# A change to a kernel

A Trainium2 kernel in raw Bass. Each change is traced through the code before it is run; then its result is given, and at the end why.

## The inputs

The reference program's inputs, by name, type and shape:

~~~text
L0_attn_x: float32 [4, 512, 128]
L0_attn_Wq: float32 [128, 128]
L0_attn_bq: float32 [128]
L0_attn_Wk: float32 [128, 128]
L0_attn_bk: float32 [128]
L0_attn_Wv: float32 [128, 128]
L0_attn_bv: float32 [128]
L0_attn_Wo: float32 [128, 128]
L0_attn_bo: float32 [128]
L0_ffn_W_r: float32 [128, 128]
L0_ffn_W_k: float32 [128, 128]
L0_ffn_W_v: float32 [128, 128]
L0_ffn_mu_r: float32 [128]
L0_ffn_mu_k: float32 [128]
L0_c: float32 [4, 128]
L0_wmod: float32 [128, 768]
~~~

## The kernel

This version passes the check below. Lines that stand in the diff are not repeated here, as marked.

~~~python
from contextlib import ExitStack
import numpy as np
import concourse.bass as bass
from concourse import mybir
F32 = mybir.dt.float32
BF16 = mybir.dt.bfloat16
ACT = mybir.ActivationFunctionType
ALU = mybir.AluOpType
AX = mybir.AxisListType
P = 128
EPS = 1e-5
GATE_FLOOR = 0.25
MASKED = -1e30
ONES = float(np.array([0x3F803F80], np.uint32).view(np.float32)[0])
def adaln_block(nc, x, Wq, bq, Wk, bk, Wv, bv, Wo, bo, W_r, W_k, W_v, mu_r, mu_k, c, wmod, out):
    B, S, E = x.shape
    D = 8
    NT = S // P
    BLK = 64
    NB = S // BLK
    REACH = P // BLK
    WIN = 2 * REACH + 1
    PAIRS = E // D // 2
    GP = 4
    NG = PAIRS // GP
# ... lines 26 to 32 stand in the diff
    ctx = ExitStack()
    with ctx:
        def sb(name, shape, dt=F32):
            return ctx.enter_context(nc.sbuf_tensor(name, shape, dt))
        def sem(name):
            return ctx.enter_context(nc.semaphore(name))
        pe, dve, act, pool, sp = nc.tensor, nc.vector, nc.scalar, nc.gpsimd, nc.sync
        s_pe, s_dve, s_act, s_pool = sem("s_pe"), sem("s_dve"), sem("s_act"), sem("s_pool")
        count, seen = {}, {}
        def done(instruction, semaphore, by=1):
            instruction.then_inc(semaphore, by)
            count[id(semaphore)] = count.get(id(semaphore), 0) + by
            return semaphore, count[id(semaphore)]
        def wait(engine, *events):
            for event in events:
                if event is None:
                    continue
                semaphore, value = event
                key = (id(engine), id(semaphore))
                if seen.get(key, 0) < value:
                    engine.wait_ge(semaphore, value)
                    seen[key] = value
        def by_pe(i):
            return done(i, s_pe)
        def by_dve(i):
            return done(i, s_dve)
        def by_act(i):
            return done(i, s_act)
        def by_pool(i):
            return done(i, s_pool)
        pool_start = [0]
        def pool_from(partition):
            if pool_start[0] != partition:
                wait(pool, (s_pool, count[id(s_pool)]))
                pool_start[0] = partition
        xt = sb("xt", [P, B * NT, E])
        w_in = sb("w_in", [P, 7, E])
        wqk = sb("wqk", [P, 2, E])
        wT = sb("wT", [P, 3, E])
        wo_gated = sb("wo_gated", [P, B, E])
        wv_gated = sb("wv_gated", [P, B, E])
        wmod_sb = sb("wmod_sb", [P, 6 * E])
        cols = sb("cols", [P, 5])
        bq_scaled = sb("bq_scaled", [P, 1])
        bo_row = sb("bo_row", [1, E])
        ones_row = sb("ones_row", [1, P])
        c_sb = sb("c_sb", [B, E])
        c_tmp = sb("c_tmp", [B, 3, E])
        siluT = sb("siluT", [P, B])
        silu_wide = sb("silu_wide", [P, B, P])
        modT = sb("modT", [P, 4, B])
        gates = sb("gates", [P, B, 2, E])
        bo_gated = sb("bo_gated", [P, B, E])
        identF = sb("identF", [P, P])
        identB = sb("identB", [P, P], BF16)
        band = sb("band", [P, 4, BLK], BF16)
        half = sb("half", [P, NT])
        warm = sb("warm", [P, 1])
        stats = sb("stats", [P, NT, 6])
        mean_var = sb("mean_var", [P, NT, 2])
        var_eps = sb("var_eps", [P, NT])
        rstd = sb("rstd", [P, NT])
        xn = sb("xn", [P, NT, E])
        hT = sb("hT", [P, S])
        qk32 = sb("qk32", [P, 2, S])
        qk_rest = sb("qk_rest", [P, 2, S])
        qk_parts = sb("qk_parts", [P, 2, PARTS, S], BF16)
        q_ops = [sb(f"q_ops{b}", [P, PAIRS, S], BF16) for b in range(B)]
        k_ops = [sb(f"k_ops{b}", [P, 2, PAIRS, S], BF16) for b in range(KBUF)]
        vals = [sb(f"vals{b}", [P, NB, PAIRS, VW]) for b in range(KBUF)]
# ... lines 103 to 108 stand in the diff
        sums_T = sb("sums_T", [P, 2, S])
        inv = sb("inv", [P, 2, NT, 2 * GP])
        o_tok = sb("o_tok", [P, NT, E])
        o_T = sb("o_T", [P, S])
        h2 = sb("h2", [P, 1 + S])
        h2_diff = sb("h2_diff", [P, S])
        mixed = sb("mixed", [P, 2, S])
        gate_r = sb("gate_r", [P, NT, E])
        k_relu = sb("k_relu", [P, S])
        k_sq = sb("k_sq", [P, S])
        y2 = sb("y2", [P, NT, E])
        ps_work = ctx.enter_context(nc.psum_tensor("ps_work", [P, 2, 2, 512], F32))
        ps_exp = ctx.enter_context(nc.psum_tensor("ps_exp", [P, 3, 512], F32))
        ps_sum = ctx.enter_context(nc.psum_tensor("ps_sum", [P, 512], F32))
        s_x = [sem(f"s_x{b}") for b in range(B)]
# ... lines 124 to 129 stand in the diff
        c_in = done(act.dma_start(c_sb[:, :], c), s_c, 16)
        x_in = {0: load_x(0)}
        wmod_in = done(act.dma_start(wmod_sb[:, :], wmod), s_wmod, 16)
        for n, w in enumerate((Wq, Wk, Wv)):
            qkv_in = done(sp.dma_start(w_in[:, n, :], w), s_qkv, 16)
        with nc.allow_non_contiguous_dma(reason="bias columns, 128 elements each"):
            for n, v in enumerate((bq, bk)):
                for m in range(2):
                    small = done(act.dma_start(cols[BLK * m:BLK * (m + 1), n:n + 1],
                                               v.rearrange("(p m d) -> m d p", m=2, d=D)[m]), s_small, 16)
            for n, v in enumerate((bv, mu_r, mu_k)):
                small = done(sp.dma_start(cols[:, 2 + n:3 + n], v.rearrange("(p a) -> p a", a=1)), s_small, 16)
        small = done(sp.dma_start(bo_row[:, :], bo.rearrange("(a d) -> a d", a=1)), s_small, 16)
        for b in range(1, B):
            x_in[b] = load_x(b)
# ... lines 145 to 155 stand in the diff
            wait(pool, e)
            for m in range(2):
                pool_from(BLK * m)
# ... lines 159 to 172 stand in the diff
            by_pool(pool.affine_select(out=band[rows, 1, :], in_=band[rows, 1, :], compare_op=ALU.is_ge, fill=MASKED,
                                       base=0, pattern=[[1, BLK]], channel_multiplier=-1))
# ... lines 175 to 186 stand in the diff
        identB_ok = by_dve(dve.tensor_copy(identB[:, :], identF[:, :]))
        slot_free = [(), ()]
        turn = [0]
        def slot():
            n = turn[0] % 2
# ... lines 192 to 197 stand in the diff
        e = by_dve(dve.tensor_scalar(c_tmp[:, 1, :], c_tmp[:, 0, :], 1.0, None, ALU.add))
        wait(dve, e)
        e = by_dve(dve.reciprocal(c_tmp[:, 2, :], c_tmp[:, 1, :]))
        wait(dve, e, c_in)
        silu_ok = by_dve(dve.tensor_tensor(c_tmp[:, 0, :], c_tmp[:, 2, :], c_sb[:, :], ALU.mult))
        n, ps = slot()
        wait(pe, silu_ok, identF_ok)
        e = by_pe(pe.transpose(ps[:, 0, 0:B], c_tmp[:, 0, :], identF[0:B, 0:B]))
        wait(dve, e)
        siluT_ok = by_dve(dve.tensor_copy(siluT[:, :], ps[:, 0, 0:B]))
        slot_free[n] = (siluT_ok,)
        wait(dve, siluT_ok)
        wide_ok = by_dve(dve.tensor_copy(silu_wide[:, :, :], siluT[:, :].unsqueeze(2).to_broadcast([P, B, P])))
        n, ps = slot()
        wait(pe, siluT_ok, wmod_in)
        for k, j in enumerate((0, 1, 3, 4)):
            e = by_pe(pe.matmul(ps[:, 0, k * B:(k + 1) * B], wmod_sb[:, j * E:(j + 1) * E], siluT[:, :],
                                start=True, stop=True))
        mod_ps = ps[:, 0, 0:4 * B].rearrange("p (k b) -> p k b", k=4)
        wait(dve, e)
        by_dve(dve.tensor_copy(modT[:, 0::2, :], mod_ps[:, 0::2, :]))
        modT_ok = by_dve(dve.tensor_scalar(modT[:, 1::2, :], mod_ps[:, 1::2, :], 1.0, None, ALU.add))
        slot_free[n] = (modT_ok,)
        wait(dve, qkv_in)
        for k in range(2):
            for m in range(2):
                wqk_ok = by_dve(dve.tensor_copy(
                    wqk[:, k, BLK * m:BLK * (m + 1)].rearrange("c (d p) -> c d p", d=D),
# ... lines 226 to 297 stand in the diff
            wait(act, e, modT_ok, last.get("hT"))
            hT_ok = by_act(act.activation(hT[:, :], ps[:, 0, :], ACT.Identity, bias=modT[:, 0, b:b + 1],
                                          scale=modT[:, 1, b:b + 1]))
            slot_free[n] = (hT_ok,)
            yield
            n, ps = slot()
# ... lines 304 to 331 stand in the diff
                for m in range(2):
                    eV = by_pe(pe.matmul(ps[BLK * m:BLK * (m + 1), 0, BLK * i:BLK * (i + 1)],
                                         hT[:, BLK * i:BLK * (i + 1)],
                                         w_in[:, 2, :].rearrange("c (p m d) -> c m p d", m=2, d=D)[:, m, :, :],
                                         start=True, stop=True))
            last["hT"] = eV
            wait(act, eV, vals_ok[b % KBUF], last.get(("vals", b % KBUF)))
            wait(dve, eV, vals_ok[b % KBUF], last.get(("vals", b % KBUF)))
            for m, eng in ((0, act), (1, dve)):
                dst = vals[b % KBUF][BLK * m:BLK * (m + 1), :, :, 16 * m:16 * m + D]
                src = ps[BLK * m:BLK * (m + 1), 0, :].rearrange("p (i h d) -> p i h d", i=NB, d=D)
                if m == 0:
                    v0 = by_act(act.copy(dst, src))
                else:
                    v1 = by_dve(dve.tensor_copy(dst, src))
            wait(dve, v0)
# ... lines 348 to 361 stand in the diff
            lo, hi = max(i - REACH, 0), min(i + REACH + 1, NB)
            return lo, hi, BLK * (lo - i + REACH), BLK * (hi - i + REACH)
        def max_scores(n, u):
            b, g = divmod(n, NG)
            pp, i2 = divmod(u, NB // 2)
            pair = GP * g + pp
            i = 2 * i2
            w0 = REACH - i - 1 if i < REACH else 0
            w1 = NB - i + REACH - 1 if i + 1 >= NB - REACH else WIN - 1
# ... lines 371 to 377 stand in the diff
                                start=True, stop=False, skip_group_check=True))
            for m in range(2):
                for j in range(2):
                    lo, hi, c0, c1 = window(i + j)
                    e = by_pe(pe.matmul(ps[BLK * j:BLK * (j + 1), m, c0:c1], q_ops[b][:, pair, BLK * (i + j):BLK * (i + j + 1)],
                                        k_ops[b % KBUF][:, m, pair, BLK * lo:BLK * hi], start=False, stop=True,
                                        skip_group_check=True))
            wait(dve, e, last.get(("neg_max", n % 2)))
            e = by_dve(dve.tensor_reduce(neg_max[:, n % 2, :, pp, i2], ps[:, :, BLK * w0:BLK * (w1 + 1)], AX.X, ALU.max,
                                         negate=True))
            slot_free[k] = (e,)
            return e
        def place_maxima(n, e):
            b, g = divmod(n, NG)
            nm = neg_max[:, n % 2, :, :, :].rearrange("p m a i -> p m (a i)")
            wait(dve, e, last.get("max_parts"))
            e = by_dve(dve.tensor_copy(max_parts[:, :, 0, :], nm))
            wait(dve, e)
            e = by_dve(dve.tensor_tensor(max_rest[:, :, :], nm, max_parts[:, :, 0, :], ALU.subtract))
            last[("neg_max", n % 2)] = e
            wait(dve, e)
            e = by_dve(dve.tensor_copy(max_parts[:, :, 1, :], max_rest[:, :, :]))
            wait(dve, e)
            e = by_dve(dve.tensor_tensor(max_parts[:, :, 2, :], max_rest[:, :, :], max_parts[:, :, 1, :], ALU.subtract))
            yield
            k, ps = slot()
            wait(pe, e)
            psb = ps[0:PARTS * GP * NB, 0, 0:P // 2].bitcast(BF16)
            e = by_pe(pe.transpose(psb, max_parts[:, :, :, :].rearrange("p m a i -> p (m a i)"), identB[:, :]))
            last["max_parts"] = e
            wait(act, e, maxima_in.get(n - 2))
# ... lines 409 to 418 stand in the diff
        probs_free = {}
        probs_in = {}
        def exp_scores(s, pp):
            n, i = divmod(s, NB)
            b, g = divmod(n, NG)
            pair = GP * g + pp
            lo, hi, c0, c1 = window(i)
# ... lines 426 to 451 stand in the diff
            lo, hi, c0, c1 = window(i)
            wait(pe, probs_in[s], *vals_in[b])
            if i == 0:
                wait(pe, last.get("ps_sum"))
            for pp in range(GP):
                e = by_pe(pe.matmul(ps_sum[VW * pp:VW * (pp + 1), BLK * lo:BLK * hi], vals[b % KBUF][:, i, GP * g + pp, :],
                                    probs[:, s % RING, pp, c0:c1], start=(i == 0), stop=(i == NB - 1),
                                    skip_group_check=True))
            probs_free[s] = last[("vals", b % KBUF)] = e
            if i == NB - 1:
                wait(act, e, last.get(("sums_T", n % 2)))
                last["ps_sum"] = by_act(act.copy(sums_T[:, n % 2, :], ps_sum[:, :]))
                return last["ps_sum"]
        def normalise(n, e):
            b, g = divmod(n, NG)
            k, ps, e = transposed(e, lambda t: sums_T[:, n % 2, t * P:(t + 1) * P])
            last[("sums_T", n % 2)] = e
            sums = ps[:, 0, :].rearrange("p (t h w) -> p t h w", t=NT, w=16)
            wait(dve, e, last.get("o_tok") if g == 0 else None)
            e = by_dve(dve.reciprocal(inv[:, n % 2, :, :], sums[:, :, :, D]))
            wait(dve, e)
            dst = o_tok[:, :, :].rearrange("p t (g h d) -> p t g h d", g=NG, d=D)[:, :, g, :, :]
            e = by_dve(dve.tensor_tensor(dst, sums[:, :, :, 0:D],
                                         inv[:, n % 2, :, :].unsqueeze(3).to_broadcast([P, NT, 2 * GP, D]), ALU.mult))
            slot_free[k] = (e,)
            normalised[n] = e
            yield
        normalised = {}
        def finish(b):
            xb = xt[:, NT * b:NT * (b + 1), :]
            n, ps, e = transposed(normalised[NG * b + NG - 1], lambda t: o_tok[:, t, :])
            last["o_tok"] = e
            wait(act, e, last.get("o_T"), small)
            e = by_act(act.activation(o_T[:, :], ps[:, 0, :], ACT.Identity, bias=cols[:, 2:3]))
            slot_free[n] = (e,)
            yield
            n, ps = slot()
            wait(pe, e, gated["w"])
            for t in range(NT):
                by_pe(pe.matmul(ps[:, 0, t * P:(t + 1) * P], ones_row[:, :], bo_gated[0:1, b, :], start=True, stop=False))
                e = by_pe(pe.matmul(ps[:, 0, t * P:(t + 1) * P], o_T[:, t * P:(t + 1) * P], wo_gated[:, b, :],
                                    start=False, stop=True))
            last["o_T"] = e
            wait(dve, e)
            e = by_dve(dve.tensor_tensor(xb, ps[:, 0, :].rearrange("p (t e) -> p t e", t=NT), xb, ALU.add))
            slot_free[n] = (e,)
            wait(dve, e)
            x1_ok = e
            xn_ok = layer_norm(b)
            yield
            n, ps, e = transposed(xn_ok, lambda t: xn[:, t, :])
            last["xn"] = e
            wait(act, e, h2_zero, last.get("h2"))
            h2_ok = by_act(act.activation(h2[:, 1:1 + S], ps[:, 0, :], ACT.Identity, bias=modT[:, 2, b:b + 1],
                                          scale=modT[:, 3, b:b + 1]))
            slot_free[n] = (h2_ok,)
            wait(pool, h2_ok, last.get("h2_diff"))
            pool_from(0)
            e = by_pool(pool.tensor_tensor(h2_diff[:, :], h2[:, 1:1 + S], h2[:, 0:S], ALU.subtract))
            yield
            wait(dve, e, small, last.get("mixed"))
            for k in range(2):
                mix_ok = by_dve(dve.scalar_tensor_tensor(mixed[:, k, :], h2_diff[:, :], cols[:, 3 + k:4 + k], h2[:, 0:S],
                                                         ALU.mult, ALU.add))
            last["h2"] = last["h2_diff"] = mix_ok
            yield
            n, ps = slot()
            wait(pe, mix_ok, gated["w"])
            for t in range(NT):
                by_pe(pe.matmul(ps[:, 0, t * P:(t + 1) * P], mixed[:, 0, t * P:(t + 1) * P], wT[:, 0, :],
                                start=True, stop=True))
            e = by_pe(pe.matmul(ps[:, 1, :], wT[:, 1, :], mixed[:, 1, :], start=True, stop=True))
            last["mixed"] = e
            wait(act, e, last.get("gate_r"), last.get("k_relu"))
            by_act(act.activation(gate_r[:, :, :].rearrange("p t e -> p (t e)"), ps[:, 0, :], ACT.Tanh, scale=0.5))
            e = by_act(act.activation(k_relu[:, :], ps[:, 1, :], ACT.Relu))
            slot_free[n] = (e,)
            wait(act, e, last.get("k_sq"))
            ksq_ok = by_act(act.square(k_sq[:, :], k_relu[:, :]))
            last["k_relu"] = ksq_ok
            yield
            n, ps = slot()
            wait(pe, ksq_ok)
            for t in range(NT):
                e = by_pe(pe.matmul(ps[:, 0, t * P:(t + 1) * P], k_sq[:, t * P:(t + 1) * P], wv_gated[:, b, :],
                                    start=True, stop=True))
            last["k_sq"] = e
            wait(dve, e, last.get("y2"))
            e = by_dve(dve.scalar_tensor_tensor(y2[:, :, :].rearrange("p t e -> p (t e)"),
                                                gate_r[:, :, :].rearrange("p t e -> p (t e)"), 1.0, ps[:, 0, :],
                                                ALU.add, ALU.mult))
            slot_free[n] = (e,)
            last["gate_r"] = e
            wait(pool, e, x1_ok)
            pool_from(0)
            e = by_pool(pool.tensor_tensor(xb, xb, y2[:, :, :], ALU.add))
            last["y2"] = e
            wait(sp, e)
            stored[0] = done(sp.dma_start(out[b].rearrange("(t p) e -> p t e", p=P), xb), s_out, 16)
            yield
        stored = [None]
        def run(steps):
            for _ in steps:
                pass
        LEAD = 4
        UNITS = GP * NB // 2
        NGROUPS = B * NG
        PREPARE = NB - 2
        run(prepare(0))
        max_done = {}
        def max_step(q):
            n, u = divmod(q, UNITS)
            if n >= NGROUPS:
                return
            e = max_scores(n, u)
            if u == UNITS - 1:
                placing.append(place_maxima(n, e))
        def clear(b):
# ... lines 570 to 582 stand in the diff
        def step(queue):
            if queue and next(queue[0], "end") == "end":
                queue.pop(0)
        placing = []
        run(clear(1))
        for q in range(UNITS):
            max_step(q)
        run(placing.pop(0))
        run(prepare(1))
        for q in range(UNITS, UNITS + 2 * LEAD):
            max_step(q)
        tasks = [gates_and_gated_weights()]
        clears = [clear(2), clear(3)]
        finished = []
        for s in range(STEPS + 1):
            n, i = divmod(s, NB)
            q = UNITS + 2 * (s + LEAD)
            e = None
            for pp in range(GP):
                if s < STEPS:
                    e = exp_scores(s, pp)
# ... lines 604 to 610 stand in the diff
                if e is not None:
                    m = (s - 1) // NB
                    finished.append((m, e))
            if finished and (i == 2 or s == STEPS):
                m, e = finished.pop(0)
                run(normalise(m, e))
                if m % NG == NG - 1:
                    tasks.append(finish(m // NG))
            if s % (NG * NB) == PREPARE and s // (NG * NB) + 2 < B:
                tasks.append(prepare(s // (NG * NB) + 2))
            step(tasks)
            step(clears)
        for t in tasks:
            run(t)
        wait(sp, stored[0])
_INS = ['L0_attn_x', 'L0_attn_Wq', 'L0_attn_bq', 'L0_attn_Wk', 'L0_attn_bk', 'L0_attn_Wv', 'L0_attn_bv',
        'L0_attn_Wo', 'L0_attn_bo', 'L0_ffn_W_r', 'L0_ffn_W_k', 'L0_ffn_W_v', 'L0_ffn_mu_r', 'L0_ffn_mu_k',
        'L0_c', 'L0_wmod']
def kernel(**inputs):
    import numpy as _np
    import concourse.bacc as _bacc
    from concourse import mybir as _mybir
    from concourse.bass_utils import run_bass_kernel_spmd as _run
    nc = _bacc.Bacc("TRN2", target_bir_lowering=False, num_devices=1)
    arrays, args = {}, []
    for name in _INS:
        a = _np.ascontiguousarray(inputs[name])
        arrays[f"in_{name}_dram"] = a
        args.append(nc.dram_tensor(f"in_{name}_dram", a.shape, _mybir.dt.from_np(a.dtype), kind="ExternalInput").ap())
    shape = inputs['L0_attn_x'].shape
    args.append(nc.dram_tensor("out_0_dram", shape, _mybir.dt.float32, kind="ExternalOutput").ap())
    adaln_block(nc, *args)
    r = _run(nc, [arrays], core_ids=[0])
    return r.results[0]["out_0_dram"]
~~~

## The check

Each version is built for the chip and then run in the instruction-level simulator with its race detector on. The run must end, and the outputs must be finite and agree with the reference within bounds. A version can fail by a data race, a semaphore race, a deadlock, NaN or inf, wrong values, a read of memory that it has not written, or a refusal by the build. The simulator fills memory that was never written with NaN and refuses most reads of bytes that still belong to an earlier tile. The race detector takes semaphore waits and drains, with what follows from them, as order. Queue order serves between TensorE's matmuls and transposes, except in the row-tile case below; on another engine it does not order a compute instruction's write after an earlier compute instruction's read, whatever the distance. It also counts as data races, when nothing orders them, two engines on one PSUM bank and 32-partition quadrant, reads included; two matmuls from different row tiles of one tiling mode into one bank and quadrant; and two Pool instructions in which different Q7 cores both read or both write the same 16 partitions, the cores being counted from each operand's start partition. A wait on an engine's compute instruction covers its earlier compute instructions. Most reads of SBUF or PSUM bytes last written under another tensor's name are refused, padding included.

## Change 1, to the kernel above

~~~diff
--- before.py
+++ after.py
@@ -26,7 +26,8 @@
     STEPS = B * NG * NB
     PARTS = 3
     PRODUCTS = [(0, 0), (0, 1), (1, 0), (1, 1), (0, 2), (2, 0)]
-    ROWS = len(PRODUCTS) * D
+    ROWS = len(PRODUCTS) * 2 * D
+    MAX_ROWS = 2 * PARTS
     KBUF = 3
     VW = 32
     assert E == P and S % P == 0 and NG * GP == PAIRS and GP * VW == P
@@ -103,6 +104,7 @@
         neg_max = sb("neg_max", [P, 2, 2, GP, NB // 2])
         max_rest = sb("max_rest", [P, 2, GP * NB // 2])
         max_parts = sb("max_parts", [P, 2, PARTS, GP * NB // 2], BF16)
+        max_ones = sb("max_ones", [MAX_ROWS, 2, S], BF16)
         max_rows = sb("max_rows", [2 * PARTS * GP * NB // 2, 2, P], BF16)
         RING = 4
         probs = sb("probs", [P, RING, GP, WIN * BLK])
@@ -124,6 +126,8 @@
         s_c, s_wmod, s_qkv, s_mix, s_small, s_out = (sem(n) for n in ("s_c", "s_wmod", "s_qkv", "s_mix", "s_small", "s_out"))
         s_q = [sem(f"s_q{b}") for b in range(B)]
         s_k = [sem(f"s_k{b}") for b in range(B)]
+        s_k_second = sem("s_k_second")
+        s_ones = [sem(f"s_ones{b}") for b in range(KBUF)]
         s_max = [sem(f"s_max{n}") for n in range(B * NG)]
         def load_x(b):
             return done(sp.dma_start(xt[:, NT * b:NT * (b + 1), :], x[b].rearrange("(t p) e -> p t e", p=P)), s_x[b], 16)
@@ -145,11 +149,20 @@
             if b == 1:
                 for n, w in enumerate((Wo, W_r, W_k, W_v)):
                     mix_in = done(sp.dma_start(w_in[:, 3 + n, :], w), s_mix, 16)
-        q_clear, k_clear, vals_ok = {}, {}, {}
+        q_clear, k_clear, vals_ok, ones_in = {}, {}, {}, {}
         def words(t):
             return t.rearrange("p a s -> p (a s)").bitcast(F32)
         def clear_q(b):
             q_clear[b] = by_pool(pool.memset(words(q_ops[b][:, :, :]), 0.0))
+        def clear_k(b):
+            for m in range(2):
+                k_clear[b] = by_pool(pool.memset(words(k_ops[b][:, m, :, :]), 0.0))
+        def load_ones(b):
+            wait(sp, k_clear[b], max_ones_ok)
+            for m in range(2):
+                ones_in[b] = done(sp.dma_start(k_ops[b][ROWS:ROWS + MAX_ROWS, m, :, :],
+                                               max_ones[:, m, :].unsqueeze(1).to_broadcast([MAX_ROWS, PAIRS, S])),
+                                  s_ones[b], 16)
         def clear_vals(b):
             pool_from(0)
             e = by_pool(pool.memset(vals[b][:, :, :, :], 0.0))
@@ -159,14 +172,14 @@
                 vals_ok[b] = by_pool(pool.memset(vals[b][BLK * m:BLK * (m + 1), :, :, 16 * m + D:16 * m + D + 1], 1.0))
         half_ok = by_pool(pool.memset(half[:, :], -0.5))
         by_pool(pool.memset(identF[:, :], 0.0))
+        max_ones_set = by_pool(pool.memset(max_ones[:, :, :], 1.0))
         zeroed = by_pool(pool.memset(band[:, :, :], 0.0))
         wait(pool, zeroed)
         pool_from(0)
         identF_ok = by_pool(pool.affine_select(out=identF[:, :], in_=identF[:, :], compare_op=ALU.not_equal, fill=1.0,
                                                base=0, pattern=[[-1, P]], channel_multiplier=1))
         clear_q(0)
-        h0, h1 = slice(0, BLK), slice(BLK, P)
-        by_pool(pool.memset(words(k_ops[0][h0, 1, :, :]), 0.0))
+        clear_k(0)
         for m in range(2):
             rows = slice(BLK * m, BLK * (m + 1))
             pool_from(BLK * m)
@@ -175,12 +188,17 @@
             by_pool(pool.affine_select(out=band[rows, 2, :], in_=band[rows, 2, :], compare_op=ALU.is_ge,
                                        fill=MASKED, base=0, pattern=[[-1, BLK]], channel_multiplier=1))
             band_ok = by_pool(pool.memset(band[rows, 3 * m, :], MASKED))
-        k_clear[0] = by_pool(pool.memset(words(k_ops[0][h1, 0, :, :]), 0.0))
+        pool_from(0)
+        wait(pool, max_ones_set)
+        for m in range(2):
+            sign = 1 if m else -1
+            max_ones_ok = by_pool(pool.affine_select(
+                out=max_ones[:, m, :], in_=max_ones[:, m, :], compare_op=ALU.is_ge, fill=0.0,
+                base=-PARTS if m else PARTS - 1, pattern=[[0, S]], channel_multiplier=sign))
+        load_ones(0)
         clear_vals(0)
         wait(act, half_ok)
         by_act(act.activation(warm[:, :], half[:, 0:1], ACT.Exp))
-        by_dve(dve.memset(words(k_ops[0][h0, 0, :, :]), ONES))
-        k_clear_dve = by_dve(dve.memset(words(k_ops[0][h1, 1, :, :]), ONES))
         ones_set = by_dve(dve.memset(ones_row[:, :], 1.0))
         h2_zero = by_dve(dve.memset(h2[:, 0:1], 0.0))
         wait(dve, identF_ok)
@@ -192,6 +210,71 @@
             turn[0] += 1
             wait(pe, *slot_free[n])
             return n, ps_work[:, n, :, :]
+        def gates_and_gated_weights():
+            n, ps = slot()
+            wait(pe, wide_ok)
+            for b in range(B):
+                e = by_pe(pe.matmul(ps[:, b // 2, (b % 2) * 2 * E:(b % 2 + 1) * 2 * E],
+                                    silu_wide[:, b, :],
+                                    wmod_sb[:, :].rearrange("p (k e) -> p k e", k=6)[:, 2::3, :], start=True, stop=True))
+            raw = ps[:, :, :].rearrange("p a f -> p (a f)")
+            wait(dve, e)
+            gate_sign, gate_size = (t[:, :, :].rearrange("p k s -> p (k s)") for t in (mixed, sums_T))
+            gates_flat = gates[:, :, :, :].rearrange("p b k e -> p (b k e)")
+            e = by_dve(dve.tensor_scalar(gate_sign, raw, 0.0, 0.5, ALU.is_ge, ALU.subtract))
+            wait(dve, e)
+            e = by_dve(dve.scalar_tensor_tensor(gate_size, gate_sign, 2.0, raw, ALU.mult, ALU.mult))
+            slot_free[n] = (e,)
+            wait(dve, e)
+            gates_ok = by_dve(dve.scalar_tensor_tensor(gates_flat, gate_size, GATE_FLOOR, gate_sign,
+                                                       ALU.max, ALU.mult))
+            last["mixed"] = last["sums_T", 0] = last["sums_T", 1] = gates_ok
+            yield
+            n, ps = slot()
+            wait(pe, ones_set, small, mix_in)
+            e = by_pe(pe.matmul(ps[:, 0, 0:E], ones_row[:, :], bo_row[:, :], start=True, stop=True))
+            for k in range(3):
+                eT = by_pe(pe.transpose(ps[:, 1, k * E:(k + 1) * E], w_in[:, 4 + k, :], identF[:, :]))
+            wait(dve, e, eT, gates_ok, mix_in)
+            by_dve(dve.scalar_tensor_tensor(bo_gated[:, :, :], gates[:, :, 0, :], 2.0,
+                                            ps[:, 0, 0:E].unsqueeze(1).to_broadcast([P, B, E]), ALU.mult, ALU.mult))
+            e = by_dve(dve.tensor_copy(wT[:, :, :], ps[:, 1, 0:3 * E].rearrange("p (k e) -> p k e", k=3)))
+            slot_free[n] = (e,)
+            wait(dve, e)
+            by_dve(dve.scalar_tensor_tensor(wo_gated[:, :, :], gates[:, :, 0, :], 2.0,
+                                            w_in[:, 3, :].unsqueeze(1).to_broadcast([P, B, E]), ALU.mult, ALU.mult))
+            gated["w"] = by_dve(dve.tensor_tensor(wv_gated[:, :, :], gates[:, :, 1, :],
+                                                  wT[:, 2, :].unsqueeze(1).to_broadcast([P, B, E]), ALU.mult))
+            yield
+        gated = {}
+        last = {}
+        def layer_norm(b):
+            wait(dve, last.get("rstd"))
+            for t in range(NT):
+                e = by_dve(dve.bn_stats(stats[:, t, :], xt[:, NT * b + t, :]))
+            wait(dve, e)
+            for t in range(NT):
+                e = by_dve(dve.bn_aggr(mean_var[:, t, :], stats[:, t, :]))
+            wait(dve, e)
+            e = by_dve(dve.tensor_scalar(var_eps[:, :], mean_var[:, :, 1], EPS, None, ALU.add))
+            wait(pool, e, last.get("xn_made"))
+            pool_from(0)
+            e = by_pool(pool.tensor_tensor(rstd[:, :], var_eps[:, :], half[:, :], ALU.pow))
+            last["rstd"] = e
+            wait(dve, e, last.get("xn"))
+            for t in range(NT):
+                e = by_dve(dve.tensor_scalar(xn[:, t, :], xt[:, NT * b + t, :], mean_var[:, t, 0:1], rstd[:, t:t + 1],
+                                             ALU.subtract, ALU.mult))
+            last["xn_made"] = e
+            return e
+        def transposed(xn_ok, source):
+            n, ps = slot()
+            wait(pe, xn_ok)
+            for t in range(NT):
+                e = by_pe(pe.transpose(ps[:, 0, t * P:(t + 1) * P], source(t), identF[:, :]))
+            return n, ps, e
+        wait(dve, x_in[0])
+        first_xn = layer_norm(0)
         wait(act, c_in)
         e = by_act(act.activation(c_tmp[:, 0, :], c_sb[:, :], ACT.Exp, scale=-1.0))
         wait(dve, e)
@@ -226,72 +309,12 @@
                     w_in[:, k, :].rearrange("c (p m d) -> c m d p", m=2, d=D)[:, m, :, :]))
         wait(dve, small)
         wqk_ok = by_dve(dve.tensor_scalar(bq_scaled[:, :], cols[:, 0:1], D ** -0.5, None, ALU.mult))
-        def gates_and_gated_weights():
-            n, ps = slot()
-            wait(pe, wide_ok)
-            for b in range(B):
-                e = by_pe(pe.matmul(ps[:, b // 2, (b % 2) * 2 * E:(b % 2 + 1) * 2 * E],
-                                    silu_wide[:, b, :],
-                                    wmod_sb[:, :].rearrange("p (k e) -> p k e", k=6)[:, 2::3, :], start=True, stop=True))
-            raw = ps[:, :, :].rearrange("p a f -> p (a f)")
-            wait(dve, e)
-            gate_sign, gate_size = (t[:, :, :].rearrange("p k s -> p (k s)") for t in (mixed, sums_T))
-            gates_flat = gates[:, :, :, :].rearrange("p b k e -> p (b k e)")
-            e = by_dve(dve.tensor_scalar(gate_sign, raw, 0.0, 0.5, ALU.is_ge, ALU.subtract))
-            wait(dve, e)
-            e = by_dve(dve.scalar_tensor_tensor(gate_size, gate_sign, 2.0, raw, ALU.mult, ALU.mult))
-            slot_free[n] = (e,)
-            wait(dve, e)
-            gates_ok = by_dve(dve.scalar_tensor_tensor(gates_flat, gate_size, GATE_FLOOR, gate_sign,
-                                                       ALU.max, ALU.mult))
-            last["mixed"] = last["sums_T", 0] = last["sums_T", 1] = gates_ok
-            yield
-            n, ps = slot()
-            wait(pe, ones_set, small, mix_in)
-            e = by_pe(pe.matmul(ps[:, 0, 0:E], ones_row[:, :], bo_row[:, :], start=True, stop=True))
-            for k in range(3):
-                eT = by_pe(pe.transpose(ps[:, 1, k * E:(k + 1) * E], w_in[:, 4 + k, :], identF[:, :]))
-            wait(dve, e, eT, gates_ok, mix_in)
-            by_dve(dve.scalar_tensor_tensor(bo_gated[:, :, :], gates[:, :, 0, :], 2.0,
-                                            ps[:, 0, 0:E].unsqueeze(1).to_broadcast([P, B, E]), ALU.mult, ALU.mult))
-            e = by_dve(dve.tensor_copy(wT[:, :, :], ps[:, 1, 0:3 * E].rearrange("p (k e) -> p k e", k=3)))
-            slot_free[n] = (e,)
-            wait(dve, e)
-            by_dve(dve.scalar_tensor_tensor(wo_gated[:, :, :], gates[:, :, 0, :], 2.0,
-                                            w_in[:, 3, :].unsqueeze(1).to_broadcast([P, B, E]), ALU.mult, ALU.mult))
-            gated["w"] = by_dve(dve.tensor_tensor(wv_gated[:, :, :], gates[:, :, 1, :],
-                                                  wT[:, 2, :].unsqueeze(1).to_broadcast([P, B, E]), ALU.mult))
-            yield
-        gated = {}
-        last = {}
-        def layer_norm(b):
-            wait(dve, last.get("rstd"))
-            for t in range(NT):
-                e = by_dve(dve.bn_stats(stats[:, t, :], xt[:, NT * b + t, :]))
-            wait(dve, e)
-            for t in range(NT):
-                e = by_dve(dve.bn_aggr(mean_var[:, t, :], stats[:, t, :]))
-            wait(dve, e)
-            e = by_dve(dve.tensor_scalar(var_eps[:, :], mean_var[:, :, 1], EPS, None, ALU.add))
-            wait(pool, e, last.get("xn_made"))
-            pool_from(0)
-            e = by_pool(pool.tensor_tensor(rstd[:, :], var_eps[:, :], half[:, :], ALU.pow))
-            last["rstd"] = e
-            wait(dve, e, last.get("xn"))
-            for t in range(NT):
-                e = by_dve(dve.tensor_scalar(xn[:, t, :], xt[:, NT * b + t, :], mean_var[:, t, 0:1], rstd[:, t:t + 1],
-                                             ALU.subtract, ALU.mult))
-            last["xn_made"] = e
-            return e
-        def transposed(xn_ok, source):
-            n, ps = slot()
-            wait(pe, xn_ok)
-            for t in range(NT):
-                e = by_pe(pe.transpose(ps[:, 0, t * P:(t + 1) * P], source(t), identF[:, :]))
-            return n, ps, e
         def prepare(b):
-            wait(dve, x_in[b])
-            xn_ok = layer_norm(b)
+            if b == 0:
+                xn_ok = first_xn
+            else:
+                wait(dve, x_in[b])
+                xn_ok = layer_norm(b)
             yield
             n, ps, e = transposed(xn_ok, lambda t: xn[:, t, :])
             last["xn"] = e
@@ -304,28 +327,42 @@
             wait(pe, hT_ok, wqk_ok, qkv_in)
             for k in range(2):
                 e = by_pe(pe.matmul(ps[:, k, :], wqk[:, k, :], hT[:, :], start=True, stop=True))
-            wait(act, e, wqk_ok, last.get("qk32"))
-            by_act(act.activation(qk32[:, 0, :], ps[:, 0, :], ACT.Identity, bias=bq_scaled[:, 0:1], scale=D ** -0.5))
-            qk_ok = by_act(act.activation(qk32[:, 1, :], ps[:, 1, :], ACT.Identity, bias=cols[:, 1:2]))
-            slot_free[n] = (qk_ok,)
-            wait(act, qk_ok, *last.get("parts_read", ()))
-            e = by_act(act.copy(qk_parts[:, :, 0, :], qk32[:, :, :]))
-            def load_parts(part, ready):
-                for engine, k, ops, clear in ((sp, 0, q_ops[b][:, :, :].unsqueeze(1), q_clear[b]),
-                                              (sp if b else pool, 1, k_ops[b % KBUF], k_clear[b % KBUF])):
-                    wait(engine, ready, clear, last.get(("k_ops", b % KBUF)) if k == 1 else None)
-                    for r, product in enumerate(PRODUCTS):
-                        if product[k] != part:
-                            continue
-                        for m in range(2):
-                            h, rows = slice(BLK * m, BLK * (m + 1)), slice(BLK * m + D * r, BLK * m + D * (r + 1))
-                            e = done(engine.dma_start(ops[rows, m * k, :, :], qk_parts[h, k, part, :]), (s_q, s_k)[k][b], 16)
-                    ops_in[b, k] = e
-            load_parts(0, e)
-            wait(pool, e)
-            pool_from(0)
-            e = by_pool(pool.tensor_tensor(qk_rest[:, :, :], qk32[:, :, :], qk_parts[:, :, 0, :], ALU.subtract))
-            last["qk32"] = e
+            event = e
+            wait(act, e, wqk_ok, last.get("qk32"), *last.get("parts_read", ()))
+            sub, by_sub = (dve, by_dve) if b == 0 else (pool, by_pool)
+            def subtract(rest, value, part):
+                if b:
+                    pool_from(0)
+                return by_sub(sub.tensor_tensor(rest, value, part, ALU.subtract))
+            def load_parts(k, part, ready):
+                rows = [2 * D * r for r, product in enumerate(PRODUCTS) if product[k] == part]
+                if k == 0:
+                    wait(sp, ready, q_clear[b])
+                    for r in rows:
+                        ops_in[b, 0] = done(sp.dma_start(q_ops[b][r:r + 2 * D, :, :], qk_parts[:, 0, part, :]), s_q[b], 16)
+                    return
+                for m in range(2):
+                    second = b == 0 and m == 1
+                    engine = pool if second else sp
+                    wait(engine, ready, k_clear[b % KBUF], last.get(("k_ops", b % KBUF)))
+                    for r in rows:
+                        ops_in[b, 1 + m] = done(
+                            engine.dma_start(k_ops[b % KBUF][r + D * m:r + D * (m + 1), m, :, :],
+                                             qk_parts[BLK * m:BLK * (m + 1), 1, part, :]),
+                            s_k_second if second else s_k[b], 16)
+            rest_ok = [None, None]
+            for k in range(2):
+                value, part = qk32[:, k, :], qk_parts[:, k, 0, :]
+                if k == 0:
+                    e = by_act(act.activation(value, ps[:, 0, :], ACT.Identity, bias=bq_scaled[:, 0:1], scale=D ** -0.5))
+                else:
+                    e = by_act(act.activation(value, ps[:, 1, :], ACT.Identity, bias=cols[:, 1:2]))
+                    slot_free[n] = (e,)
+                wait(act, e)
+                e = by_act(act.copy(part, value))
+                wait(sub, e)
+                last["qk32"] = rest_ok[k] = subtract(qk_rest[:, k, :], value, part)
+                load_parts(k, 0, e)
             yield
             n, ps = slot()
             for i in range(NB):
@@ -348,14 +385,15 @@
             slot_free[n] = (v0, v1)
             vals_in[b] = (v0, v1)
             yield
-            wait(act, e)
-            e = by_act(act.copy(qk_parts[:, :, 1, :], qk_rest[:, :, :]))
-            load_parts(1, e)
-            wait(pool, e)
-            pool_from(0)
-            e = by_pool(pool.tensor_tensor(qk_parts[:, :, 2, :], qk_rest[:, :, :], qk_parts[:, :, 1, :], ALU.subtract))
-            load_parts(2, e)
-            last["parts_read"] = ops_in[b, 0], ops_in[b, 1]
+            for k in range(2):
+                value, part = qk_rest[:, k, :], qk_parts[:, k, 1, :]
+                wait(act, rest_ok[k])
+                e = by_act(act.copy(part, value))
+                load_parts(k, 1, e)
+                wait(sub, e)
+                e = subtract(qk_parts[:, k, 2, :], value, part)
+                load_parts(k, 2, e)
+            last["parts_read"] = ops_in[b, 0], ops_in[b, 1], ops_in[b, 2]
             yield
         vals_in, ops_in, maxima_in = {}, {}, {}
         def window(i):
@@ -371,7 +409,7 @@
             b0 = 0 if i < REACH else 1
             b1 = 3 if i + 1 >= NB - REACH else 2
             k, ps = slot()
-            wait(pe, ops_in[b, 0], ops_in[b, 1], band_ok, identB_ok)
+            wait(pe, ops_in[b, 0], ops_in[b, 1], ops_in[b, 2], ones_in[b % KBUF], band_ok, identB_ok)
             for m in range(2):
                 wide = ps[:, m, 0:WIN * BLK].rearrange("p (w s) -> p w s", w=WIN)
                 by_pe(pe.matmul(wide[:, w0:w1 + 1:w1 - w0, :], identB[:, :], band[:, b0:b1 + 1:b1 - b0, :],
@@ -409,10 +447,8 @@
             e = by_act(act.copy(max_rows[:, n % 2, :], psb))
             slot_free[k] = (e,)
             wait(sp, e)
-            for m in range(2):
-                r, h = BLK * m + ROWS, PARTS * GP * NB // 2
-                maxima_in[n] = done(sp.dma_start(q_ops[b][r:r + PARTS, GP * g:GP * (g + 1), :],
-                                                 max_rows[h * m:h * (m + 1), n % 2, :]), s_max[n], 16)
+            maxima_in[n] = done(sp.dma_start(q_ops[b][ROWS:ROWS + MAX_ROWS, GP * g:GP * (g + 1), :],
+                                             max_rows[:, n % 2, :]), s_max[n], 16)
             yield
         exp_free = [None] * 3
         exp_turn = [0]
@@ -426,26 +462,24 @@
             k = exp_turn[0] % 3
             exp_turn[0] += 1
             wait(pe, maxima_in[n], exp_free[k])
+            w0, w1 = (0 if i >= REACH else None), (WIN - 1 if i < NB - REACH else None)
+            wide = ps_exp[:, k, 0:WIN * BLK].rearrange("p (w s) -> p w s", w=WIN)
+            if w0 is not None and w1 is not None:
+                by_pe(pe.matmul(wide[:, w0:w1 + 1:w1 - w0, :], identB[:, :], band[:, 1:3, :],
+                                start=True, stop=False, skip_group_check=True))
+            else:
+                w = w1 if w0 is None else w0
+                by_pe(pe.matmul(wide[:, w, :], identB[:, :], band[:, 1 if w1 is None else 2, :],
+                                start=True, stop=False, skip_group_check=True))
             for m in range(2):
                 e = by_pe(pe.matmul(ps_exp[BLK * m:BLK * (m + 1), k, c0:c1],
                                     k_ops[b % KBUF][:, m, pair, BLK * i:BLK * (i + 1)],
-                                    q_ops[b][:, pair, BLK * lo:BLK * hi], start=True, stop=True))
+                                    q_ops[b][:, pair, BLK * lo:BLK * hi], start=False, stop=True,
+                                    skip_group_check=True))
             last[("k_ops", b % KBUF)] = e
             wait(act, e, probs_free.get(s - RING))
             exp_free[k] = by_act(act.activation(probs[:, s % RING, pp, c0:c1], ps_exp[:, k, c0:c1], ACT.Exp))
             return exp_free[k]
-        def mask_probs(s, e):
-            i = s % NB
-            wait(pool, e)
-            for w, sign in ((0, 1), (WIN - 1, -1)):
-                if not (i >= REACH if w == 0 else i < NB - REACH):
-                    continue
-                for m in range(2):
-                    t = probs[BLK * m:BLK * (m + 1), s % RING, :, w * BLK:(w + 1) * BLK]
-                    pool_from(BLK * m)
-                    e = by_pool(pool.affine_select(out=t, in_=t, compare_op=ALU.is_ge, fill=0.0, base=0,
-                                                   pattern=[[0, GP], [sign, BLK]], channel_multiplier=-sign))
-            probs_in[s] = e
         def weighted_sums(s):
             n, i = divmod(s, NB)
             b, g = divmod(n, NG)
@@ -570,13 +604,10 @@
             if b < KBUF:
                 clear_vals(b)
                 yield
-                for m in range(2):
-                    h = slice(BLK * m, BLK * (m + 1))
-                    pool_from(BLK * m)
-                    by_pool(pool.memset(words(k_ops[b][h, m, :, :]), ONES))
-                    yield
-                    k_clear[b] = by_pool(pool.memset(words(k_ops[b][h, 1 - m, :, :]), 0.0))
-                    yield
+                pool_from(0)
+                clear_k(b)
+                load_ones(b)
+                yield
             pool_from(0)
             q_clear[b] = by_pool(pool.memset(words(q_ops[b][:, :, :]), 0.0))
             yield
@@ -604,7 +635,7 @@
                 if pp % 2 == 1:
                     max_step(q + pp // 2)
             if s < STEPS:
-                mask_probs(s, e)
+                probs_in[s] = e
             step(placing)
             if s >= 1:
                 e = weighted_sums(s - 1)
~~~

### Trace

1. The diff, hunk by hunk.
 - `ROWS` goes to 96, and `MAX_ROWS` = 6.
 - SBUF `max_ones` [6, 2, S] bf16 is added.
 - Semaphores `s_k_second` and `s_ones[3]` are added.
 - `clear_k` and `load_ones` are added. Pool zeroes a whole `k_ops` buffer, then DMAs fill rows 96:102.
 - The Vector memsets of `ONES` go, and two `affine_select` on `max_ones` come in.
 - The gates generator and `layer_norm` move up. `first_xn` is issued early.
 - `prepare` splits q and k; batch 0 subtracts on Vector. `ops_in[b, 2]` is new.
 - `max_scores` waits on more events.
 - `place_maxima` uses one DMA.
 - `exp_scores` adds a band matmul and `mask_probs` goes.
 - `clear(b)` uses the new helpers.

2. Sizes. The code uses 512-wide rows over S, so S=512, NB=8, E=128, PAIRS=8, PARTS=3. Six products of 16 rows fill 0:96, and 96+6=102 fits 128 partitions. `max_ones` adds 2 KiB per partition.

3. Row layout. `wqk` is permuted to m, d, p, so partition 64m+8d+p of `qk_parts` holds head half m. The q DMA moves [128, 512] into [16, 8, 512], giving row 8m+d, pair p. The k DMA moves 64 partitions to rows r+8m. Both orders agree. The other half's rows of `k_ops[:, m]` stay zero from `clear_k`, so each m contracts only its own q rows.

4. Maxima. `max_parts` flattens m, a, i into 2·3·16=96 rows, and 96×128 equals 6×4×512. Row 96+3m+a gets part a of half m. `base=PARTS - 1`, multiplier -1, keeps rows 0..2 for m=0. Base -3, multiplier +1, keeps rows 3..5 for m=1. During `max_scores` those q rows are still zero for that group, because the maxima DMA follows the group's last reduction. Values agree.

5. Is `max_ones` ready before its DMA? Pool memset, `wait(pool, max_ones_set)`, two selects on disjoint columns, then `wait(sp, k_clear[b], max_ones_ok)`. `pool_from(0)` precedes the selects after the start-64 loop. In `clear(b)`, `pool_from(0)` also precedes `clear_k`. `ones_in[b]` is the second DMA's count, 32, the final value of `s_ones[b]`. PE waits for it.

6. The early `layer_norm(0)`: `half` is written by Pool, and `wait(pool, zeroed)` covers it before the `pow`. `wait(dve, x_in[0])` precedes the statistics, and `transposed` waits on `first_xn`. No PSUM slot is taken earlier than before.

7. Masking in `exp_scores`. The old select kept x-p>=0 at w=0 and p-x>=0 at w=4; band 1 and band 2 have those same tests. For i=0, `w0` is None, w=4, band 2. For i=4 both are used. For i=7, w=0, band 1. Some edge always exists, so every pass has one `start=True` matmul over all 128 partitions. The Trainium skill's PSUM page says that clears the bank's bits in written quadrants, so the two later matmuls add over the band columns and overwrite elsewhere. All contract over 128 partitions, so no row tiles differ. `exp_free[k]` guards the bank.

8. Removing `mask_probs` removes the Pool wait on ACT. `probs_in[s] = e` is the last exponential, and PE waits on it, covering the four. The ring write keeps `probs_free.get(s - RING)`.

9. `qk_rest` and `qk_parts` reuse between batches. ACT waits `last["parts_read"]` and `last["qk32"]` before writing; Pool's new write waits on ACT's copy, which follows ACT's own earlier read. The part-2 DMA follows the old part-2 subtraction, so that read is covered too, provided the wait covers all the DMAs. In batch 0, Vector waits on each ACT copy and ACT waits `rest_ok[k]`.

10. The DMA semaphores of `load_parts`. Products whose second entry is 0, 1, 2 number 3, 2, 1. For b=0, m=0 issues six on SP to `s_k[0]` (96) and m=1 six on Pool to `s_k_second` (96). Both stored waits are final counts.

11. For b=1 `second` is false, so both halves increment `s_k[1]` from SP. Counts: part 0, m=0 to 48, m=1 to 96; part 1, m=0 to 128, m=1 to 160; part 2, m=0 to 176, m=1 to 192. So `ops_in[1, 1]` is (`s_k[1]`, 176) and `ops_in[1, 2]` is (`s_k[1]`, 192).

12. Does a wait at 176 get emitted? `wait(pe, ops_in[b, 0], ops_in[b, 1], ops_in[b, 2], ...)` goes in order; `seen` is 0 for PE on `s_k[1]`, so `wait_ge(176)` is emitted, then `wait_ge(192)`. ACT does the same through `last["parts_read"]` at batch 2.

13. Which increments can meet 176? The part-2 DMAs of m=0 and m=1 are issued back to back; the second `wait(engine, ready, ...)` finds all its events already seen. Nothing makes the twelfth wait for the eleventh. The Trainium skill's DMA page says completion is not FIFO per issuing engine, and that two DMAs in flight on one semaphore can satisfy an intermediate count early. So DMA 12's increments can stand in for DMA 11's at 176. That is a wait which different increments can meet.

14. Is data hurt? 192 is awaited right after by the same engine, so memory accesses stay ordered and values stay right. The fault is only in the wait at 176. `s_q[b]`, `s_ones[b]` and `s_max[n]` are awaited at final counts.

15. Remaining places. The closure of the q and k slot in `prepare` is one ACT event after both reads. `k_ops[0]` reuse by b=3 waits on `last[("k_ops", 0)]`. SP waits on instructions issued earlier, so no cycle shows. Vector and Pool operands are SBUF in the subtractions.

16. Weighing. The only fault found is the intermediate wait on `s_k[b]` for b>=1, present on every run and met first in `max_scores` of batch 1. No data race, wrong value or deadlock was found. The doubt is whether same-queue DMAs from SP count as ordered in the check; by the stated completion rule they do not. The forecast is a semaphore race.

Verdict before the run: it fails with a semaphore race (chance of passing: 34 in 100).

### Result

The version failed with a semaphore race.

~~~text
SemaphoreRace: PE (I-838) waits for semaphore $119 s_k1 >= 176, which can be met by SP (I-475) (incremented it to 16), SP (I-476) (incremented it to 32), SP (I-477) (incremented it to 48), SP (I-478) (incremented it to 64), SP (I-479) (incremented it to 80), SP (I-480) (incremented it to 96), SP (I-515) (incremented it to 112), SP (I-516) (incremented it to 128), SP (I-517) (incremented it to 144), SP (I-518) (incremented it to 160), SP (I-522) (incremented it to 176) and also by SP (I-476) (incremented it to 32), SP (I-477) (incremented it to 48), SP (I-478) (incremented it to 64), SP (I-479) (incremented it to 80), SP (I-480) (incremented it to 96), SP (I-515) (incremented it to 112), SP (I-516) (incremented it to 128), SP (I-517) (incremented it to 144), SP (I-518) (incremented it to 160), SP (I-522) (incremented it to 176), SP (I-523) (incremented it to 192): on hardware the wait may
~~~

## Trying a fix

Steps 11 to 13 of the trace found this fault: the message's PE wait (I-838) for `s_k1` >= 176 is `ops_in[1, 1]`, and SP's I-523, which reaches 192, can stand in for I-522. A repair must make `max_scores` and `last["parts_read"]` wait only for 192.

~~~diff
--- before.py
+++ after.py
@@ -394,4 +394,6 @@
                 e = subtract(qk_parts[:, k, 2, :], value, part)
                 load_parts(k, 2, e)
+            if b:
+                ops_in[b, 1] = ops_in[b, 2]
             last["parts_read"] = ops_in[b, 0], ops_in[b, 1], ops_in[b, 2]
             yield
~~~

For b >= 1 both entries now hold 192, the total of the twelve DMAs on `s_k[b]`, so neither PE nor ACT waits for a partial count. Batch 0 keeps its two semaphores, each awaited at 96. `prepare` sets the entry before `max_scores` reads that batch, and no semaphore or buffer is added. The remaining risk is a second fault hidden behind the first, perhaps in the moved setup or the band matmul; none was found. Chance of passing: 84 in 100.

The patched version passed the check.

The run confirms that the version with both entries at 192 passes; the patched version was not run on a chip. The patch removes the 176 wait on PE and on ACT. It only quiets the check: the same engines already waited for 192 next, so every access is ordered as it was before the patch. It gives up no part of the change. The try's demand that a repair must wait only for 192 is too strict: a semaphore of its own for each half, as batch 0 has, would also leave only final counts. Batch 0 keeps its two semaphores, and no other printed place needs mending.

## Why change 1 failed

The deciding rule is the check's own: a wait must not be one that different sets of increments can meet. The Trainium skill's DMA page supplies the ground, since completion is not FIFO per issuing engine. In the original kernel both halves stored into one `ops_in[b, k]`, so only the last total was awaited.

Only the checker objects: in the code the failing version waits for 192 straight after 176 on the same engine, before any dependent instruction, so an early pass at 176 exposes no data.

The trace in hindsight. The forecast was right. Steps 11 to 13 decided it, and their counts hold. Step 13's substitution of the twelfth DMA for the eleventh is one case of the rule; the message prints the set that lacks the first. Step 14 holds, since 192 is awaited next on the same engine.

Step 16's doubt, whether DMAs queued on SP count as ordered, is settled for their increments on one semaphore: the check does not take these as ordered. The patched version keeps the masks, row layout and early `layer_norm` that steps 3 to 9 closed.

To carry over. When a change splits one DMA completion event into several, check whether they still share a semaphore. A wait for a partial count passes the check where every increment it leaves out is ordered after the wait or after the increments it counts. Where neither holds, as here, wait for the total of those DMAs or give each event its own semaphore. The check refuses the partial wait even if the total is awaited next.
